# A change to a kernel

A Trainium2 kernel in raw Bass for eight cores. Each change is traced through the code before it is run; then its result is given, and at the end why.

## The inputs

From the reference program:

~~~python
kernel_name = 'mk_adj_seq_d4_adj_r2_3fea8d'
~~~

The reference program's inputs, by name, type and shape, before any split over the cores:

~~~text
x: float32 [8, 1024, 256]
adj: int32 [8, 1024, 1024]
L0_gnn_ln1_g: float32 [256]
L0_gnn_ln1_b: float32 [256]
L0_gnn_ln2_g: float32 [256]
L0_gnn_ln2_b: float32 [256]
L0_gnn_wq: float32 [256, 256]
L0_gnn_bq: float32 [256]
L0_gnn_wk: float32 [256, 256]
L0_gnn_bk: float32 [256]
L0_gnn_wv: float32 [256, 256]
L0_gnn_bv: float32 [256]
L0_gnn_wo: float32 [256, 256]
L0_gnn_bo: float32 [256]
L0_gnn_w1: float32 [256, 1024]
L0_gnn_b1: float32 [1024]
L0_gnn_w2: float32 [1024, 256]
L0_gnn_b2: float32 [256]
L1_gnn_W: float32 [512, 256]
L1_gnn_b: float32 [256]
L1_gnn_gamma: float32 [256]
L1_gnn_beta: float32 [256]
L2_gnn_Wq: float32 [256, 256]
L2_gnn_Wk: float32 [256, 256]
L2_gnn_Wv: float32 [256, 256]
L2_gnn_Wo: float32 [256, 256]
L2_gnn_bo: float32 [256]
L2_gnn_gamma: float32 [256]
L2_gnn_beta: float32 [256]
L3_gnn_Wq: float32 [2, 128, 256]
L3_gnn_bq: float32 [2, 128]
L3_gnn_Wk: float32 [2, 128, 256]
L3_gnn_bk: float32 [2, 128]
L3_gnn_Wc: float32 [2, 256, 256]
L3_gnn_ln_g: float32 [2, 256]
L3_gnn_ln_b: float32 [2, 256]
~~~

## The kernel

This version passes the check below. Parts that the changes do not touch are left out, as marked.

~~~python
import concourse.bass as bass
from concourse import mybir
from contextlib import ExitStack
F32 = mybir.dt.float32
F32R = mybir.dt.float32r
I32 = mybir.dt.int32
ALU = mybir.AluOpType
ACT = mybir.ActivationFunctionType
P = 128
D = 256
DC = D // P
BIG = 1.0e30
# ... lines 13 to 15 left out
class Preload:
    def __init__(self, nc, ctx, N, w1, w2, w_fold, w_dir, gamma, beta, b1, b2):
# ... lines 18 to 23 left out
        self.count = 16 * (3 + len(w_fold) + len(self.rows))
        self.col = ctx.enter_context(nc.sbuf_tensor("mlp_col", [P, 2, DC], F32))
        self.b1_col = ctx.enter_context(nc.sbuf_tensor("mlp_b1_col", [P, b1.shape[0] // P], F32))
        self.b2_row = ctx.enter_context(nc.sbuf_tensor("mlp_b2_row", [P, D], F32))
# ... lines 28 to 43 left out
class FirstNorm:
    def __init__(self, nc, ctx, x, z, tiles):
        def sb(name, shape):
            return ctx.enter_context(nc.sbuf_tensor(f"first_{name}", shape, F32))
        self.x, self.z, self.tiles = x, z, tiles
        self.stats, self.mean_var, self.c = sb("stats", [P, tiles, 6]), sb("mean_var", [P, tiles, 2]), sb("c", [P, 4, tiles])
        self.stats_part, self.stats_done, self.c_part, self.c_done, self.z_done = (
            nc.alloc_semaphore(name=f"first_{n}") for n in ("stats_part", "stats_done", "c_part", "c_done", "z_done"))
# ... lines 52 to 71 left out
class AttentionWeights:
    def __init__(self, nc, ctx, tag, wq, wk, wv, wo, bq, bk, bo, gamma, beta, score_scale, preload=None):
        def sb(name, shape, dt=F32):
            return ctx.enter_context(nc.sbuf_tensor(f"{tag}_{name}", shape, dt))
# ... lines 76 to 89 left out
        self.w_in, self.w_ps, self.w_part = (nc.alloc_semaphore(name=f"{tag}_{n}") for n in ("w_in", "w_ps", "w_part"))
# ... lines 91 to 131 left out
def attention_layers(nc, consts, x_in, x_other, out, stored, mask, xT, qT, v, weights, N):
    T = N // P
    HALF = 512
# ... lines 135 to 149 left out
    with nc.cleanup_on_exit(), ExitStack() as ctx:
        def sb(name, shape, dt=F32):
            return ctx.enter_context(nc.sbuf_tensor(f"att_{name}", shape, dt))
        def pb(name, shape):
            return ctx.enter_context(nc.psum_tensor(f"att_{name}", shape, F32))
        def sem(name):
            return nc.alloc_semaphore(name=f"att_{name}")
# ... lines 157 to 170 left out
        ln_c = [sb(f"ln_c{j}", [P, 4]) for j in range(2)]
        ps_s = [pb(f"ps_s{j}", [P, N]) for j in range(2)]
        ps_t = pb("ps_t", [P, N])
        ps_o = pb("ps_o", [P, HALF])
# ... lines 175 to 239 left out
        def _(act):
# ... lines 241 to 267 left out
            def normalise(g):
                l, t = divmod(g, T)
                act.wait_ge(rstd_done, g + 1)
                act.activation(xs[(l + 1) % 2][:, t, :], y[g % 2][:], ACT.Identity, bias=ln_c[g % 2][:, 2:3],
                               scale=ln_c[g % 2][:, 1:2]).then_inc(normed, 1)
# ... lines 273 to 285 left out
        def _(pe):
            def three(out, l_hi, l_lo, r_hi, r_lo, n, last):
                pe.matmul(out, l_hi, r_hi, start=(n == 0), stop=False)
                pe.matmul(out, l_hi, r_lo, start=False, stop=False)
                return pe.matmul(out, l_lo, r_hi, start=False, stop=(n == last))
# ... lines 291 to 338 left out
            def turn(g):
                if g % T == 0:
                    pe.wait_ge(proj_lo, base[g // T + 1])
                pe.wait_ge(shifted, g + 1)
                for h in range(2):
                    if g > 0:
                        pe.wait_ge(exp_done, 2 * (g - 1) + h + 1)
                    for k in range(h * T // 2, (h + 1) * T // 2):
                        mm = pe.transpose(ps_t[:, k * P:(k + 1) * P], score[g % 2][:, k * P:(k + 1) * P], ident[:])
                    mm.then_inc(turned, 1)
# ... lines 349 to 378 left out
        def _(dve):
# ... lines 380 to 442 left out
            def norm_last(l):
# ... lines 444 to 451 left out
                dve.wait_ge(rstd_part, 3 * g + 2)
                dve.scalar_tensor_tensor(new, row[:], ln_c[g % 2][:, 1:2], w.beta_row[:], ALU.mult, ALU.add).then_inc(last_done, 1)
# ... lines 454 to 486 left out
def direction_layer(nc, tag, consts, nextT, nextQ, nextV, following, x_tok, x_new, adj, mask, adjT, w_parts, bias, gamma, beta, N):
# ... lines 488 to 491 left out
    HALF = 512
    NEXT = TURNED_BEFORE // 2
    with nc.cleanup_on_exit(), ExitStack() as ctx:
        def sb(name, shape, dt=F32):
            return ctx.enter_context(nc.sbuf_tensor(f"{tag}_{name}", shape, dt))
        def pb(name, shape):
            return ctx.enter_context(nc.psum_tensor(f"{tag}_{name}", shape, F32))
        def sem(name):
            return nc.alloc_semaphore(name=f"{tag}_{name}")
# ... lines 501 to 512 left out
        stats, mean_var, ln_c = sb("stats", [P, 6]), sb("mean_var", [P, 2]), sb("ln_c", [P, 4])
        ring = [pb(f"ring{i}", [P, HALF]) for i in range(RING)]
        ps_o = [pb(f"ps_o{i}", [P, 2, HALF]) for i in range(2)]
        names = ("rows_in kind_const_made ones_made proj_full proj_hi proj_lo kind1_made kind2_part kind2_made out_full out_read "
                 "fin_part stats_done rstd_part rstd_done normed new_part new_done mask_made")
        (rows_in, kind_const_made, ones_made, proj_full, proj_hi, proj_lo, kind1_made, kind2_part, kind2_made, out_full, out_read,
         fin_part, stats_done, rstd_part, rstd_done, normed, new_part, new_done, mask_made) = (sem(n) for n in names.split())
        adj_in = [sem(f"adj_in{j}") for j in range(2)]
        mask_in = sem("mask_in")
# ... lines 522 to 549 left out
        def _(pool):
            pool.wait_ge(rows_in, 16 * 3)
            for t in range(T):
                pool.wait_ge(stats_done, t + 1)
                pool.tensor_tensor(ln_c[:, 0:1], mean_var[:, 1:2], small[:, 2:3], ALU.add).then_inc(rstd_part, 1)
                pool.wait_ge(rstd_part, 3 * t + 1)
                pool.tensor_tensor(ln_c[:, 1:2], ln_c[:, 0:1], small[:, 0:1], ALU.pow).then_inc(rstd_part, 1)
                pool.wait_ge(rstd_part, 3 * t + 2)
                pool.tensor_tensor(ln_c[:, 3:4], mean_var[:, 0:1], ln_c[:, 1:2], ALU.mult).then_inc(rstd_part, 1)
                pool.wait_ge(rstd_part, 3 * t + 3)
                pool.tensor_tensor(ln_c[:, 2:3], ln_c[:, 3:4], small[:, 1:2], ALU.mult).then_inc(rstd_done, 1)
                if t < T - 1:
                    pool.wait_ge(normed, t + 1)
                    pool.tensor_tensor(x_new[:, t, :], x_new[:, t, :], gamma_row[:], ALU.mult).then_inc(new_part, 1)
                    pool.wait_ge(new_part, t + 1)
                    pool.tensor_tensor(x_new[:, t, :], x_new[:, t, :], beta_row[:], ALU.add).then_inc(new_done, 1)
        @block.scalar
        def _(act):
            def high(n):
                ps, hi, _ = parts_of(n)
                act.wait_ge(proj_full, n + 1)
                act.activation(hi, ps, ACT.Identity).then_inc(proj_hi, 1)
            def make_kind2(t):
# ... lines 573 to 576 left out
                if t >= 2:
                    act.wait_ge(out_full, t - 1)
                act.activation(kind2[j][:], off[j][:], ACT.Relu, bias=kind_const[:, 1:2], scale=-1.0).then_inc(kind2_made, 1)
            def normalise(t):
                act.wait_ge(rstd_done, t + 1)
                act.activation(x_new[:, t, :], y[:], ACT.Identity, bias=ln_c[:, 2:3], scale=ln_c[:, 1:2]).then_inc(normed, 1)
# ... lines 583 to 596 left out
        def _(pe):
            def three(out, l_hi, l_lo, r_hi, r_lo, n, last):
                pe.matmul(out, l_hi, r_hi, start=(n == 0), stop=False)
                pe.matmul(out, l_hi, r_lo, start=False, stop=False)
                return pe.matmul(out, l_lo, r_hi, start=False, stop=(n == last))
            def turn(n, src, i):
                for c in range(DC):
                    for j in range(2):
                        mm = pe.transpose(ring[n % RING][:, (2 * c + j) * P:(2 * c + j + 1) * P],
                                          src[:, 2 * i + j, c * P:(c + 1) * P], ident[:])
                mm.then_inc(proj_full, 1)
# ... lines 608 to 626 left out
            def aggregate(t):
# ... lines 628 to 639 left out
                mm.then_inc(out_full, 1)
# ... lines 641 to 662 left out
        def _(dve):
# ... lines 664 to 668 left out
            def low(n):
                ps, hi, lo = parts_of(n)
                dve.wait_ge(proj_hi, n + 1)
                dve.tensor_tensor(lo, ps, hi.bitcast(F32), ALU.subtract).then_inc(proj_lo, 1)
            def make_kind1(t):
                j = t % 2
                dve.wait_ge(adj_in[j], 16 * (t // 2 + 1))
                if t >= 2:
                    dve.wait_ge(out_full, t - 1)
                dve.tensor_scalar(kind1[j][:], adj_sb[j][:], 1.0, None, ALU.is_equal).then_inc(kind1_made, 1)
            def finish(t):
                j = t % 2
                dve.wait_ge(out_full, t + 1)
                dve.tensor_scalar(cnt[:], ps_o[j][:, :, D:D + 1], TINY, None, ALU.add).then_inc(fin_part, 1)
# ... lines 683 to 685 left out
                dve.scalar_tensor_tensor(mean1[:], ps_o[j][:, 0, 0:D], inv[:, 0, :], bias_row[:], ALU.mult, ALU.add).then_inc(fin_part, 1)
                dve.wait_ge(fin_part, 5 * t + 3)
                dve.scalar_tensor_tensor(mean12[:], ps_o[j][:, 1, 0:D], inv[:, 1, :], mean1[:], ALU.mult, ALU.add).then_inc(fin_part, 1)
# ... lines 689 to 691 left out
                dve.scalar_tensor_tensor(y[:], mean12[:], 0.0, x_tok[:, t, :], ALU.max, ALU.add).then_inc(out_read, 1)
# ... lines 693 to 695 left out
                dve.bn_aggr(mean_var[:], stats[:]).then_inc(stats_done, 1)
            for n in range(NP):
# ... lines 698 to 700 left out
                if n in MASKS_AT:
                    dve.wait_ge(mask_in, 16)
                    make_mask(dve, mask, EARLY_MASKS + MASKS_AT.index(n)).then_inc(mask_made, 1)
# ... lines 704 to 711 left out
            dve.wait_ge(stats_done, T)
            dve.scalar_tensor_tensor(y[:], y[:], mean_var[:, 0:1], gamma_row[:], ALU.subtract, ALU.mult).then_inc(fin_part, 1)
            low(NP + NEXT - 1)
            dve.wait_ge(fin_part, 5 * T + 1)
            dve.wait_ge(rstd_part, 3 * T - 1)
            dve.scalar_tensor_tensor(x_new[:, T - 1, :], y[:], ln_c[:, 1:2], beta_row[:], ALU.mult, ALU.add).then_inc(new_done, 1)
# ... lines 718 to 726 left out
class HeadsBias:
    def __init__(self, nc, ctx, tag, adj, N):
        def sb(name, shape, dt=F32):
            return ctx.enter_context(nc.sbuf_tensor(f"{tag}_{name}", shape, dt))
# ... lines 731 to 733 left out
        self.bias = [sb(f"bias{j}", [P, N]) for j in range(2)]
        self.adj_in = [nc.alloc_semaphore(name=f"{tag}_adj_in{j}") for j in range(2)]
        self.mask_made, self.edge_made, self.bias_made = (
            nc.alloc_semaphore(name=f"{tag}_{n}") for n in ("mask_made", "edge_made", "bias_made"))
    def load(self, sp, g):
        sp.dma_start(self.bias[g % 2][:].bitcast(I32), self.adj_t[g]).then_inc(self.adj_in[g % 2], 16)
    def make_mask(self, dve, g):
        dve.wait_ge(self.edge_made, 2 * g + 2)
        dve.tensor_scalar(self.bias[g % 2][:], self.bias[g % 2][:].bitcast(I32), 0.0, BIG, ALU.is_le, ALU.mult).then_inc(self.mask_made, 1)
# ... lines 743 to 749 left out
    def make_bias(self, pool, g):
        pool.wait_ge(self.mask_made, g + 1)
        pool.tensor_tensor(self.bias[g % 2][:], self.bias[g % 2][:], self.edges[g % 2][:], ALU.subtract).then_inc(self.bias_made, 1)
# ... lines 753 to 756 left out
def heads_project(nc, tag, consts, x_in, x_tok, qT, kT, q_stack, k_stack, qk_in, v, bias, g1, b1, wq, bq, wk, bk, wv, bv, N):
    T = N // P
    HALF = 512
# ... lines 760 to 766 left out
    with nc.cleanup_on_exit(), ExitStack() as ctx:
        def sb(name, shape, dt=F32):
            return ctx.enter_context(nc.sbuf_tensor(f"{tag}_{name}", shape, dt))
        def sem(name):
            return nc.alloc_semaphore(name=f"{tag}_{name}")
# ... lines 772 to 776 left out
        col = sb("col", [P, 4, DC])
# ... lines 778 to 784 left out
        zT_hi, zT_lo = sb("zT_hi", [P, DC, N], F32R), sb("zT_lo", [P, DC, N], F32R)
        stats, mean_var, ln_c = sb("stats", [P, T, 6]), sb("mean_var", [P, T, 2]), sb("ln_c", [P, 4, T])
# ... lines 787 to 790 left out
        (vec_in, bv_in, ready, vec_turned, col_made, gain_made, wide_made, shift_qk, shift_v, by_dim_made, sum_made, ordered, qk_bias_made, v_bias_made,
         w_scaled, w_high, w_split, full, high, low, stat_part, stats_done, rstd_part, rstd_done, z_done_a, z_done_d) = (sem(n) for n in names.split())
        x_loaded = [sem(f"x_loaded{j}") for j in range(XQ)]
        w_in = [sem(f"w_in{i}") for i in range(3)]
# ... lines 795 to 801 left out
        def _(sp):
            for j in range(XQ):
                part = slice(j * T // XQ, (j + 1) * T // XQ)
# ... lines 805 to 812 left out
            for c in range(DC):
                sp.wait_ge(low, AT["K", c, 1] + 1)
                stack_chunk(sp, k_stack, kT, K_PARTS, qk_in[c], c, slice(0, N))
                sp.wait_ge(low, max(AT["K", c, 1], AT["Q", c, 0]) + 1)
                stack_chunk(sp, q_stack, qT, Q_PARTS, qk_in[c], c, slice(0, EARLY_TILES * P))
        @block.gpsimd
        def _(pool):
            pool.memset(ident[:], 0.0).then_inc(ready, 1)
            for k, value in enumerate((-0.5, -1.0, EPS)):
# ... lines 822 to 825 left out
            for j in range(2):
                half = slice(j * HT, (j + 1) * HT)
                e = [small[:, k:k + 1].to_broadcast([P, HT]) for k in range(3)]
                pool.wait_ge(stats_done, (j + 1) * HT)
                pool.tensor_tensor(ln_c[:, 0, half], mean_var[:, half, 1], e[2], ALU.add).then_inc(rstd_part, 1)
                pool.wait_ge(rstd_part, 3 * j + 1)
                pool.tensor_tensor(ln_c[:, 1, half], ln_c[:, 0, half], e[0], ALU.pow).then_inc(rstd_part, 1)
                pool.wait_ge(rstd_part, 3 * j + 2)
                pool.tensor_tensor(ln_c[:, 3, half], mean_var[:, half, 0], ln_c[:, 1, half], ALU.mult).then_inc(rstd_part, 1)
                pool.wait_ge(rstd_part, 3 * j + 3)
                pool.tensor_tensor(ln_c[:, 2, half], ln_c[:, 3, half], e[1], ALU.mult).then_inc(rstd_done, 1)
            bias.make_bias(pool, 0)
        @block.scalar
        def _(act):
            for i, vector in enumerate((g1, b1, bq, bk)):
                act.dma_start(vec_rows[:, i, :], vector.rearrange("(c p) -> c p", p=P)).then_inc(vec_in, 16)
            def normalise(j):
                act.wait_ge(rstd_done, j + 1)
                for t in range(j * HT, j * HT + HT // 2):
                    act.activation(z[:, t, :], x_tok[:, t, :], ACT.Identity, bias=ln_c[:, 2, t:t + 1],
                                   scale=ln_c[:, 1, t:t + 1]).then_inc(z_done_a, 1)
            normalise(0)
            for n, tile in enumerate(SEQ):
# ... lines 849 to 853 left out
                if tile[0] == "X":
                    ts = slice(2 * tile[1] * P, (2 * tile[1] + 2) * P)
                    act.activation(zT_hi[:, :, ts], ring[n % RING][:].rearrange("p (c n) -> p c n", c=DC), ACT.Identity).then_inc(high, 1)
                else:
# ... lines 858 to 860 left out
                    s = slice(k * HALF, (k + 1) * HALF)
                    act.activation((qT, kT)[kind == "K"][0][:, m, s], ring[n % RING][:], ACT.Identity,
# ... lines 863 to 867 left out
        def _(pe):
            def three(out, l_hi, l_lo, r_hi, r_lo, n, last):
                pe.matmul(out, l_hi, r_hi, start=(n == 0), stop=False)
                pe.matmul(out, l_hi, r_lo, start=False, stop=False)
                return pe.matmul(out, l_lo, r_hi, start=False, stop=(n == last))
            def shift_columns(i):
                pe.wait_ge(col_made, 1)
                pe.wait_ge(w_in[i], 16)
                for m in range(DC):
                    for c in range(DC):
                        mm = pe.matmul(ps_c[:, 8 + i * DC + m:9 + i * DC + m],
                                       w_raw[i][:, c, m * P:(m + 1) * P], col[:, 1, c:c + 1], start=(c == 0), stop=(c == DC - 1))
# ... lines 880 to 884 left out
            def keep_busy(count):
                for i in range(count):
# ... lines 887 to 894 left out
            for n, tile in enumerate(SEQ):
# ... lines 896 to 899 left out
                if kind == "X":
                    pe.wait_ge((z_done_a, z_done_d)[tile[1] % 2], HT // 2 * (tile[1] // 2 + 1))
# ... lines 902 to 905 left out
                elif kind == "V":
# ... lines 907 to 913 left out
                    for r in range(2):
                        t = 2 * tile[1] + r
                        ts = slice(t * P, (t + 1) * P)
                        for c in range(DC):
                            mm = three(ps[:, r * D:(r + 1) * D], zT_hi[:, c, ts], zT_lo[:, c, ts], w_hi[2][:, c, :],
                                       w_lo[2][:, c, :], c, DC - 1)
                else:
# ... lines 921 to 927 left out
                    ws, ts = slice(m * P, (m + 1) * P), slice(k * HALF, (k + 1) * HALF)
                    for c in range(DC):
                        mm = three(ps[:], w_hi[which][:, c, ws], w_lo[which][:, c, ws], zT_hi[:, c, ts], zT_lo[:, c, ts], c, DC - 1)
# ... lines 931 to 939 left out
        def _(dve):
            def statistics(j):
                tiles = range(j * HT, (j + 1) * HT)
                for t in tiles:
                    if t * XQ % T == 0:
                        dve.wait_ge(x_loaded[t * XQ // T], 16)
                    dve.bn_stats(stats[:, t, :], x_tok[:, t, :]).then_inc(stat_part, 1)
                dve.wait_ge(stat_part, (j + 1) * HT)
                for t in tiles:
                    dve.bn_aggr(mean_var[:, t, :], stats[:, t, :]).then_inc(stats_done, 1)
            def normalise(j):
                dve.wait_ge(rstd_done, j + 1)
                for t in range(j * HT + HT // 2, (j + 1) * HT):
                    dve.tensor_scalar(z[:, t, :], x_tok[:, t, :], ln_c[:, 1, t:t + 1], ln_c[:, 2, t:t + 1], ALU.mult, ALU.add)\
                       .then_inc(z_done_d, 1)
            def high_weights(i):
                dve.wait_ge(w_in[i], 16)
                for c in range(DC):
                    dve.tensor_scalar(w_gain[i][:, c, :], w_raw[i][:, c, :], q_gain[:, c:c + 1] if i == 0 else col[:, 0, c:c + 1],
                                      None, ALU.mult).then_inc(w_scaled, 1)
                dve.wait_ge(w_scaled, DC * (1, 0, 2)[i] + DC)
                dve.tensor_copy(by_head(w_hi[i], i), in_heads(w_gain[i])).then_inc(w_high, 1)
            def low_weights(i):
                dve.wait_ge(w_high, (1, 0, 2)[i] + 1)
                dve.tensor_tensor(by_head(w_lo[i], i), in_heads(w_gain[i]), by_head(w_hi[i], i).bitcast(F32), ALU.subtract).then_inc(w_split, 1)
            def sum_columns(i):
                dve.wait_ge(shift_qk, 2 - i)
                dve.tensor_tensor(qk_sum[:, i, :], ps_c[:, 8 + i * DC:8 + (i + 1) * DC], col[:, 2 + i, :], ALU.add).then_inc(sum_made, 1)
            def bias_columns(i):
                dve.wait_ge(ordered, 2 - i)
                dve.tensor_scalar(qk_bias[:, i, :], ps_c[:, 16 + i * DC:16 + (i + 1) * DC], (SCALE, 1.0)[i], None, ALU.mult).then_inc(qk_bias_made, 1)
# ... lines 971 to 974 left out
            dve.tensor_copy(col[:], ps_c[:, 0:4 * DC].rearrange("p (i c) -> p i c", i=4)).then_inc(col_made, 1)
# ... lines 976 to 980 left out
            dve.tensor_scalar(q_gain[:], col[:, 0, :], SCALE, None, ALU.mult).then_inc(gain_made, 1)
            for n, tile in enumerate(SEQ):
# ... lines 983 to 993 left out
                if tile == ("K", 1, 1):
                    low_weights(2)
                    bias_columns(0)
                    for c in range(DC):
                        dve.tensor_copy(shift_wide[:, c, :], col[:, 1, c:c + 1].to_broadcast([P, P])).then_inc(wide_made, 1)
                if tile == ("V", 0):
                    dve.wait_ge(bv_in, 16)
                    dve.wait_ge(shift_v, 1)
                    dve.tensor_tensor(v_bias[:], ps_c[:, D:2 * D], bv_row[:], ALU.add).then_inc(v_bias_made, 1)
# ... lines 1003 to 1007 left out
                if tile[0] == "X":
                    ts = slice(2 * tile[1] * P, (2 * tile[1] + 2) * P)
                    dve.tensor_tensor(zT_lo[:, :, ts], ring[n % RING][:].rearrange("p (c n) -> p c n", c=DC),
                                      zT_hi[:, :, ts].bitcast(F32), ALU.subtract).then_inc(low, 1)
                elif tile[0] == "V":
                    k = tile[1]
                    dve.tensor_tensor(v[:, 2 * k:2 * k + 2, :, :], ring[n % RING][:].rearrange("p (t h d) -> p t h d", t=2, h=H),
                                      v_bias[:].rearrange("p (h d) -> p h d", h=H).unsqueeze(1).to_broadcast([P, 2, H, HD]),
                                      ALU.add).then_inc(low, 1)
                else:
                    kind, m, k = tile
                    s = slice(k * HALF, (k + 1) * HALF)
# ... lines 1020 to 1022 left out
                    dve.scalar_tensor_tensor(lo[:, m, s], ring[n % RING][:], qk_bias[:, int(kind == "K"), m:m + 1],
                                             hi[:, m, s].bitcast(F32), ALU.add, ALU.subtract).then_inc(low, 1)
                if tile == ("Q", 1, 0):
                    bias.make_mask(dve, 0)
def heads_attend(nc, tag, consts, x_res, x_new, qT, kT, q_stack, k_stack, qk_in, v, bias, preload, first_norm, wo, bo, N):
    T = N // P
    HALF = 512
    NG = H // GROUP
    STEPS = T * H
    LAST = STEPS - 1
    with nc.cleanup_on_exit(), ExitStack() as ctx:
        def sb(name, shape, dt=F32):
            return ctx.enter_context(nc.sbuf_tensor(f"{tag}_{name}", shape, dt))
        def pb(name, shape):
            return ctx.enter_context(nc.psum_tensor(f"{tag}_{name}", shape, F32))
        def sem(name):
            return nc.alloc_semaphore(name=f"{tag}_{name}")
# ... lines 1040 to 1051 left out
        ps_t = [pb(f"ps_t{i}", [P, HALF]) for i in range(3)]
        ps_o = pb("ps_o", [P, 2, NG, P])
        TURN_ATT = [H - 1] * (T - 1) + [H - 2]
        slots = []
        for n in range(STEPS):
            g, h = divmod(n, H)
            slots += [("turn", n, 0), ("turn", n, 1)]
            slots += [("raw", g - 1)] * (g > 0 and h == 5) + [("out", g - 2)] * (g > 1 and h == 1) + [("att", g - 1)] * (g > 0 and h == TURN_ATT[g])
        slots += [("out", T - 2), ("raw", T - 1), ("att", T - 1), ("out", T - 1)]
        slot_at = {use: i for i, use in enumerate(slots)}
        def bank(*use):
            return ps_t[slot_at[use] % len(ps_t)]
        names = ("w_in w_part w_split score_full taken exp_done turned evac_a evac_d "
                 "group_out raw_done raw_turned inv_done att_done attT_full attT_high attT_low wo_full x_done res_ready")
        (w_in, w_part, w_split, score_full, taken, exp_done, turned, evac_a, evac_d,
         group_out, raw_done, raw_turned, inv_done, att_done, attT_full, attT_high, attT_low, wo_full, x_done, res_ready) = (sem(n) for n in names.split())
        block = ctx.enter_context(nc.Block())
        @block.sync
        def _(sp):
            for c in range(DC):
                stack_chunk(sp, q_stack, qT, Q_PARTS, qk_in[DC], c, slice(EARLY_TILES * P, N))
# ... lines 1073 to 1081 left out
        def _(pool):
            bias.make_bias(pool, 1)
            pool.wait_ge(w_in, 16 * 2)
            pool.tensor_tensor(x_res[:], x_res[:], bo_row[:].unsqueeze(1).to_broadcast([P, T, D]), ALU.add).then_inc(res_ready, 1)
# ... lines 1086 to 1088 left out
            pool.tensor_tensor(wo_lo[:], wo_raw[:], wo_hi[:].bitcast(F32), ALU.subtract).then_inc(w_split, 1)
# ... lines 1090 to 1093 left out
        def _(act):
            def exps(n):
# ... lines 1096 to 1099 left out
                act.activation(prob[n % 2][:], score[n % 3][:], ACT.Exp, bias=row_min[n % 3][:], scale=-1.0,
                               accum_out=sums[g % 3][:, h:h + 1]).then_inc(exp_done, 1)
            def evacuate(n):
                act.wait_ge(turned, 2 * n + 1)
                act.activation(probT[n // GROUP % 2][:, n % GROUP, 0:T // 2, :],
                               bank("turn", n, 0)[:].rearrange("p (t n) -> p t n", n=P), ACT.Copy).then_inc(evac_a, 1)
            def raw_out(g):
                act.wait_ge(group_out, g + 1)
                act.activation(outT[:], ps_o[:, g % 2, :, :], ACT.Copy).then_inc(raw_done, 1)
            def att_high(g):
                act.wait_ge(attT_full, g + 1)
                act.activation(attT_hi[:], bank("att", g)[:, 0:D].rearrange("p (c n) -> p c n", c=DC), ACT.Identity)\
# ... lines 1112 to 1131 left out
        def _(pe):
            def three(out, l_hi, l_lo, r_hi, r_lo, n, last):
                pe.matmul(out, l_hi, r_hi, start=(n == 0), stop=False)
                pe.matmul(out, l_hi, r_lo, start=False, stop=False)
                return pe.matmul(out, l_lo, r_hi, start=False, stop=(n == last))
            def scores(n):
# ... lines 1138 to 1144 left out
                for k in range(2):
                    mm = pe.matmul(ps_s[n % 2][:, k * HALF:(k + 1) * HALF], q_stack[:, h, g * P:(g + 1) * P],
                                   k_stack[:, h, k * HALF:(k + 1) * HALF], start=True, stop=True)
                mm.then_inc(score_full, 1)
            def wait_free(*use):
# ... lines 1150 to 1152 left out
                last = slots[i - len(ps_t)]
                if last[0] == "turn":
                    pe.wait_ge((evac_a, evac_d)[last[2]], last[1] + 1)
                elif last[0] == "raw":
                    pe.wait_ge(att_done, last[1] + 1)
                elif last[0] == "att":
                    pe.wait_ge(attT_low, last[1] + 1)
                else:
                    pe.wait_ge(x_done, last[1] + 1)
            def turn(n):
                pe.wait_ge(exp_done, n + 1)
                for k in range(2):
                    wait_free("turn", n, k)
                    for c in range(T // 2):
                        at = k * HALF + c * P
                        mm = pe.transpose(bank("turn", n, k)[:, c * P:(c + 1) * P], prob[n % 2][:, at:at + P], ident[:])
                    mm.then_inc(turned, 1)
            def weigh(m):
# ... lines 1171 to 1175 left out
                for c in range(T):
                    for r in range(GROUP):
                        mm = pe.matmul(ps_o[HD * r:HD * r + HD, g % 2, hg, :], v[:, c, hg * GROUP + r, :],
# ... lines 1179 to 1194 left out
            def project(g):
                pe.wait_ge(attT_low, g + 1)
                wait_free("out", g)
                for c in range(DC):
                    mm = three(bank("out", g)[:, 0:D], attT_hi[:, c, :], attT_lo[:, c, :], wo_hi[:, c, :], wo_lo[:, c, :], c, DC - 1)
# ... lines 1200 to 1202 left out
            for n in range(STEPS):
# ... lines 1204 to 1206 left out
                turn(n)
# ... lines 1208 to 1223 left out
        def _(dve):
            def take(n):
# ... lines 1226 to 1231 left out
                dve.tensor_tensor_reduce(score[n % 3][:], ps_s[n % 2][:], bias.bias[g % 2][:], 1.0, 3.0e38, ALU.add, ALU.min,
                                         row_min[n % 3][:]).then_inc(taken, 1)
            def evacuate(n):
                dve.wait_ge(turned, 2 * n + 2)
                dve.tensor_copy(probT[n // GROUP % 2][:, n % GROUP, T // 2:T, :],
                                bank("turn", n, 1)[:].rearrange("p (t n) -> p t n", n=P)).then_inc(evac_d, 1)
            def average(g):
# ... lines 1239 to 1242 left out
                dve.tensor_tensor(att[:], bank("raw", g)[:, 0:D].rearrange("p (h d) -> p h d", h=H),
                                  inv[:].to_broadcast([P, H, HD]), ALU.mult).then_inc(att_done, 1)
            def att_low(g):
                dve.wait_ge(attT_high, g + 1)
                dve.tensor_tensor(attT_lo[:], bank("att", g)[:, 0:D].rearrange("p (c n) -> p c n", c=DC),
                                  attT_hi[:].bitcast(F32), ALU.subtract).then_inc(attT_low, 1)
            def add_residual(g):
                dve.wait_ge(wo_full, g + 1)
                dve.wait_ge(res_ready, 1)
                dve.tensor_tensor(x_new[:, g, :], bank("out", g)[:, 0:D], x_res[:, g, :], ALU.add).then_inc(x_done, 1)
            take(0)
            take(1)
            for n in range(STEPS):
                g, h = divmod(n, H)
                if n + 2 < STEPS:
                    take(n + 2)
                if g > 1 and h == 0:
                    att_low(g - 2)
                if n == LAST:
                    att_low(T - 2)
                evacuate(n)
                if g > 0 and h == 5:
                    average(g - 1)
                if g > 1 and h == 1:
                    add_residual(g - 2)
                if h == 2 and g < T - 1:
                    bias.make_mask(dve, g + 1)
                if g == T - 2 and h >= H // 2 and h - H // 2 < first_norm.tiles:
                    dve.wait_ge(x_done, h - H // 2 + 1)
                    first_norm.statistics(dve, h - H // 2)
                if g == T - 1 and h == 0:
                    first_norm.aggregate(dve)
            add_residual(T - 2)
            average(T - 1)
            att_low(T - 1)
            add_residual(T - 1)
FW = 4 * D
FT = FW // P
def mlp_layer(nc, tag, consts, x_tok, x_out, preload, following, w_dir_parts, adj, N):
    HALF = 512
    CT = HALF // P
    NC = N // HALF
    with nc.cleanup_on_exit(), ExitStack() as ctx:
        def sb(name, shape, dt=F32):
            return ctx.enter_context(nc.sbuf_tensor(f"{tag}_{name}", shape, dt))
        def pb(name, shape):
            return ctx.enter_context(nc.psum_tensor(f"{tag}_{name}", shape, F32))
        def sem(name):
            return nc.alloc_semaphore(name=f"{tag}_{name}")
        ident, small = consts
        w1_raw, w2_raw, col, b1_col, b2_row = preload.w1, preload.w2, preload.col, preload.b1_col, preload.b2_row
        w1_hi, w1_lo = sb("w1_hi", [P, DC, FW], F32R), sb("w1_lo", [P, DC, FW], F32R)
        w2_hi, w2_lo = sb("w2_hi", [P, FT, D], F32R), sb("w2_lo", [P, FT, D], F32R)
        x_c, x_new = ([x[:, c * CT:(c + 1) * CT, :] for c in range(NC)] for x in (x_tok, x_out))
        z = sb("z", [P, CT, D])
# ... lines 1298 to 1321 stand in the diff
        def _(pool):
            half, minus, eps = (small[:, k:k + 1].to_broadcast([P, CT]) for k in range(3))
            def norm_consts(c):
                pool.wait_ge(stats_done, c * CT)
                pool.tensor_tensor(ln_c[:, 0, :], mean_var[:, :, 1], eps, ALU.add).then_inc(rstd_part, 1)
                pool.wait_ge(rstd_part, 3 * c - 2)
                pool.tensor_tensor(ln_c[:, 1, :], ln_c[:, 0, :], half, ALU.pow).then_inc(rstd_part, 1)
                pool.wait_ge(rstd_part, 3 * c - 1)
                pool.tensor_tensor(ln_c[:, 3, :], mean_var[:, :, 0], ln_c[:, 1, :], ALU.mult).then_inc(rstd_part, 1)
                pool.wait_ge(rstd_part, 3 * c)
# ... lines 1332 to 1338 stand in the diff
            for c in range(1, NC):
                norm_consts(c)
                residual(c)
        @block.scalar
        def _(act):
            def split_high(c):
                for d in range(DC):
                    act.wait_ge(z_full, DC * c + d + 1)
                    act.activation(zT_hi[:, d, :], ps_z[:, d, :], ACT.Identity, bias=col[:, 1, d:d + 1],
                                   scale=col[:, 0, d:d + 1]).then_inc(zT_high, 1)
            act.wait_ge(preload.loaded, preload.count)
# ... lines 1350 to 1356 stand in the diff
                    act.wait_ge(h_full, n + 1)
                    if n >= 2:
                        act.wait_ge(h_low, n - 1)
# ... lines 1360 to 1372 stand in the diff
                pe.matmul(out, l_hi, r_hi, start=(n == 0), stop=False)
                pe.matmul(out, l_hi, r_lo, start=False, stop=False)
                return pe.matmul(out, l_lo, r_hi, start=False, stop=(n == last))
# ... lines 1376 to 1382 stand in the diff
                    mm.then_inc(z_full, 1)
            turn(0)
            following.tensor(pe, ps_f)
            for c in range(NC):
                pe.wait_ge(zT_low, DC * (c + 1))
                for f in range(FT):
                    n = FT * c + f
                    if c == 0 and f * P % (FW // 2) == 0:
                        pe.wait_ge(w1_split, f * P // (FW // 2) + 1)
                    if n >= 2:
                        pe.wait_ge(h_gelu, n - 1)
                    s = slice(f * P, (f + 1) * P)
# ... lines 1395 to 1405 stand in the diff
                    s = slice(t * P, (t + 1) * P)
# ... lines 1407 to 1413 stand in the diff
            def split_low(c):
                for d in range(DC):
                    n = DC * c + d
                    dve.wait_ge(zT_high, n + 1)
                    if c > 0:
                        dve.wait_ge(zT_low, n - DC + 1)
                    dve.tensor_scalar(zT[:, d, :], ps_z[:, d, :], col[:, 0, d:d + 1], col[:, 1, d:d + 1], ALU.mult, ALU.add)\
                       .then_inc(zT_made, 1)
                    dve.wait_ge(zT_made, n + 1)
                    dve.tensor_tensor(zT_lo[:, d, :], zT[:, d, :], zT_hi[:, d, :].bitcast(F32), ALU.subtract).then_inc(zT_low, 1)
            def low_w1(k):
                dve.wait_ge(w1_high, k + 1)
                dve.tensor_tensor(w1_lo[:, :, w1_half[k]], w1_raw[:, :, w1_half[k]], w1_hi[:, :, w1_half[k]].bitcast(F32), ALU.subtract)\
                   .then_inc(w1_split, 1)
            dve.wait_ge(preload.loaded, preload.count)
# ... lines 1429 to 1443 stand in the diff
                    n = FT * c + f
                    if f % 2:
# ... lines 1446 to 1458 stand in the diff
                        following.vector(dve, 0, ps_f)
                    if c == 0 and t == 2:
                        following.vector(dve, 1)
                    if c == 0 and t == 3:
                        following.vector(dve, 2)
                    if last and t == 0:
                        dve.tensor_copy(w_dir_parts[0][:], preload.w_dir).then_inc(w_part, 1)
                    if last and t == 1:
                        dve.wait_ge(w_part, 1)
                        dve.tensor_tensor(w_dir_parts[1][:], preload.w_dir, w_dir_parts[0][:].bitcast(F32), ALU.subtract).then_inc(w_part, 1)
                    if last and 2 * t < EARLY_MASKS:
                        dve.wait_ge(mask_in[t], 16)
                        for m in (2 * t, 2 * t + 1):
                            make_mask(dve, preload.mask, m).then_inc(mask_made, 1)
def graph_net(nc, x, adj, adj_turned, ln1_g, ln1_b, ln2_g, ln2_b, wq0, bq0, wk0, bk0, wv0, bv0, wo0, bo0, w1, b1, w2, b2,
              w_dir, b_dir, gamma1, beta1, wq2, wk2, wv2, wo2, bo2, gamma2, beta2, wq3, bq3, wk3, bk3, wc3, gamma3, beta3,
              out):
    B, N, _ = x.shape
    out_stored = nc.alloc_semaphore(name="out_stored")
    T = N // P
    L, _, F = wq3.shape
    with ExitStack() as tokens:
        x_a, x_b = (tokens.enter_context(nc.sbuf_tensor(f"x_{n}", [P, T, D], F32)) for n in "ab")
        consts = [tokens.enter_context(nc.sbuf_tensor(n, [P, w], F32)) for n, w in (("ident", P), ("small", 3))]
        preload = Preload(nc, tokens, N, w1, w2, (wq2, wk2, wv2, wo2), w_dir, ln2_g, ln2_b, b1, b2)
        with ExitStack() as heads:
            qT, kT = (preload.parts(i, N) for i in range(2))
            q_stack = heads.enter_context(nc.sbuf_tensor("q_stack", [PARTS * HD, H, N], F32R))
            k_stack = heads.enter_context(nc.sbuf_tensor("k_stack", [PARTS * HD, H, N], F32R))
            v = heads.enter_context(nc.sbuf_tensor("v_heads", [P, T, H, HD], F32))
            qk_in = [nc.alloc_semaphore(name=f"qk_in{c}") for c in range(DC + 1)]
            bias = HeadsBias(nc, heads, "bias", adj, N)
            first_norm = FirstNorm(nc, heads, x_b, x_a, T // 2)
            heads_project(nc, "proj", consts, x, x_a, qT, kT, q_stack, k_stack, qk_in, v, bias, ln1_g, ln1_b, wq0, bq0, wk0, bk0, wv0, bv0, N)
            heads_attend(nc, "heads", consts, x_a, x_b, qT, kT, q_stack, k_stack, qk_in, v, bias, preload, first_norm, wo0, bo0, N)
        fold = AttentionWeights(nc, tokens, "fold_w", wq2, wk2, wv2, wo2, None, None, bo2, gamma2, beta2, float(D) ** -0.5, preload)
        w_dir_parts = [tokens.enter_context(nc.sbuf_tensor(f"w_dir_{part}", [P, 2, DC, D], F32R)) for part in ("hi", "lo")]
        mlp_layer(nc, "mlp", consts, x_b, x_a, preload, fold, w_dir_parts, adj, N)
        xT, qT = ([tokens.enter_context(nc.sbuf_tensor(f"{n}T_{part}", [P, DC, N], F32R)) for part in ("hi", "lo")] for n in "xq")
        v = [tokens.enter_context(nc.sbuf_tensor(f"v_{part}", [P, T, DV], F32R)) for part in ("hi", "lo")]
        direction_layer(nc, "dir", consts, xT, qT, v, fold, x_a, x_b, adj, preload.mask, adj_turned, w_dir_parts, b_dir, gamma1, beta1, N)
        last = [AttentionWeights(nc, tokens, f"att{k}_w", wq3[k], wk3[k], wc3[k], None, bq3[k], bk3[k], None, gamma3[k],
                                 beta3[k], float(F) ** -0.5) for k in range(L)]
        attention_layers(nc, consts, x_b, x_a, out, out_stored, preload.mask, xT, qT, v, [fold] + last, N)
# ... lines 1503 to 1513 left out
def kernel(**inputs):
# ... lines 1515 to 1518 left out
    B, N, _ = adj.shape
# ... lines 1520 to 1532 left out
~~~

## The check

Each version is built for the chip and then run in the instruction-level simulator with its race detector on. The run must end, and the outputs must be finite and agree with the reference within bounds. A version can fail by a data race, a semaphore race, a deadlock, NaN or inf, wrong values, a read of memory that it has not written, or a refusal by the build. The simulator fills memory that was never written with NaN and refuses most reads of bytes that still belong to an earlier tile.

## Change 1, to the kernel above

~~~diff
--- before.py
+++ after.py
@@ -1298,24 +1298,25 @@
         zT = sb("zT", [P, DC, HALF])
         zT_hi, zT_lo = sb("zT_hi", [P, DC, HALF], F32R), sb("zT_lo", [P, DC, HALF], F32R)
         h = [sb(f"h{i}", [P, HALF]) for i in range(2)]
-        h_hi, h_lo = sb("h_hi", [P, FT, HALF], F32R), sb("h_lo", [P, FT, HALF], F32R)
+        h_hi, h_lo = sb("h_hi", [P, NC * FT, HALF], F32R), sb("h_lo", [P, NC * FT, HALF], F32R)
         stats, mean_var, ln_c = sb("stats", [P, CT, 6]), sb("mean_var", [P, CT, 2]), sb("ln_c", [P, 4, CT])
         ps_z = pb("ps_z", [P, DC, HALF])
         ps_h = [pb(f"ps_h{i}", [P, HALF]) for i in range(2)]
         ps_o = [pb(f"ps_o{i}", [P, HALF]) for i in range(2)]
         ps_f = [pb(f"ps_f{i}", [P, HALF]) for i in range(2)]
+        w2_half = [slice(k * FT // 2, (k + 1) * FT // 2) for k in range(2)]
         w1_half = [slice(k * FW // 2, (k + 1) * FW // 2) for k in range(2)]
         names = ("w_part w1_high w1_split w2_high w2_split z_full zT_made zT_high zT_low h_full h_gelu h_high_a h_high_d h_low "
-                 "stat_part stats_done rstd_part rstd_done z_done res_done out_full x_done mask_made")
+                 "stat_part stats_done rstd_part rstd_done z_done_a z_done_d res_done out_full x_done mask_made")
         (w_part, w1_high, w1_split, w2_high, w2_split, z_full, zT_made, zT_high, zT_low, h_full, h_gelu, h_high_a, h_high_d, h_low,
-         stat_part, stats_done, rstd_part, rstd_done, z_done, res_done, out_full, x_done, mask_made) = (sem(n) for n in names.split())
+         stat_part, stats_done, rstd_part, rstd_done, z_done_a, z_done_d, res_done, out_full, x_done, mask_made) = (sem(n) for n in names.split())
         mask_in = [sem(f"mask_in{i}") for i in range(EARLY_MASKS // 2)]
         adj_t = adj[0].rearrange("(t p) m -> p t m", p=P)
         block = ctx.enter_context(nc.Block())
         @block.sync
         def _(sp):
             following.sync(sp)
-            for i, (split, count) in enumerate(((w1_split, 2), (w2_split, 1), (following.w_ps, 2))):
+            for i, (split, count) in enumerate(((w1_split, 2), (w2_split, 2), (following.w_ps, 2))):
                 sp.wait_ge(split, count)
                 sp.dma_start(preload.mask[:, 2 * i:2 * i + 2, :].bitcast(I32), adj_t[:, 2 * i:2 * i + 2, :]).then_inc(mask_in[i], 16)
         @block.gpsimd
@@ -1332,7 +1333,8 @@
                 pool.tensor_tensor(ln_c[:, 2, :], ln_c[:, 3, :], minus, ALU.mult).then_inc(rstd_done, 1)
             def residual(c):
                 if c > 0:
-                    pool.wait_ge(z_done, CT * c)
+                    pool.wait_ge(z_done_a, CT // 2 * c)
+                    pool.wait_ge(z_done_d, CT // 2 * c)
                 pool.tensor_tensor(x_c[c], x_c[c], b2_row[:].unsqueeze(1).to_broadcast([P, CT, D]), ALU.add).then_inc(res_done, 1)
             pool.wait_ge(h_low, 1)
             residual(0)
@@ -1350,7 +1352,6 @@
             act.activation(w1_hi[:, :, w1_half[0]], w1_raw[:, :, w1_half[0]], ACT.Identity).then_inc(w1_high, 1)
             split_high(0)
             act.activation(w1_hi[:, :, w1_half[1]], w1_raw[:, :, w1_half[1]], ACT.Identity).then_inc(w1_high, 1)
-            act.activation(w2_hi[:], w2_raw, ACT.Identity).then_inc(w2_high, 1)
             for c in range(NC):
                 for f in range(FT):
                     n = FT * c + f
@@ -1360,13 +1361,17 @@
                     act.activation(h[f % 2][:], ps_h[f % 2][:], ACT.Gelu, bias=b1_col[:, f:f + 1]).then_inc(h_gelu, 1)
                     if f % 2:
                         act.wait_ge(h_gelu, n + 1)
-                        act.activation(h_hi[:, f, :], h[f % 2][:], ACT.Identity).then_inc(h_high_a, 1)
-                if c + 1 < NC:
-                    act.wait_ge(rstd_done, c + 1)
-                    for t in range(CT):
-                        act.activation(z[:, t, :], x_c[c + 1][:, t, :], ACT.Identity, bias=ln_c[:, 2, t:t + 1],
-                                       scale=ln_c[:, 1, t:t + 1]).then_inc(z_done, 1)
-                    split_high(c + 1)
+                        act.activation(h_hi[:, n, :], h[f % 2][:], ACT.Identity).then_inc(h_high_a, 1)
+                    if c + 1 < NC and f == 3:
+                        act.wait_ge(rstd_done, c + 1)
+                        for t in range(CT // 2):
+                            act.activation(z[:, t, :], x_c[c + 1][:, t, :], ACT.Identity, bias=ln_c[:, 2, t:t + 1],
+                                           scale=ln_c[:, 1, t:t + 1]).then_inc(z_done_a, 1)
+                    if c + 1 < NC and f == 6:
+                        split_high(c + 1)
+                    if c == NC - 1 and f in (1, 3):
+                        k = f // 2
+                        act.activation(w2_hi[:, w2_half[k], :], w2_raw[:, w2_half[k], :], ACT.Identity).then_inc(w2_high, 1)
         @block.tensor
         def _(pe):
             def three(out, l_hi, l_lo, r_hi, r_lo, n, last):
@@ -1376,7 +1381,9 @@
             def turn(c):
                 src = z if c else x_new[0]
                 if c > 0:
-                    pe.wait_ge(z_done, CT * c)
+                    pe.wait_ge(z_done_a, CT // 2 * c)
+                    pe.wait_ge(z_done_d, CT // 2 * c)
+                    pe.wait_ge(zT_low, DC * c)
                 for d in range(DC):
                     for t in range(CT):
                         mm = pe.transpose(ps_z[:, d, t * P:(t + 1) * P], src[:, t, d * P:(d + 1) * P], ident[:])
@@ -1395,11 +1402,11 @@
                     for d in range(DC):
                         mm = three(ps_h[f % 2][:], w1_hi[:, d, s], w1_lo[:, d, s], zT_hi[:, d, :], zT_lo[:, d, :], d, DC - 1)
                     mm.then_inc(h_full, 1)
-                if c == 0:
-                    pe.wait_ge(w2_split, 1)
+                    if f == 5 and c + 1 < NC:
+                        turn(c + 1)
+            pe.wait_ge(w2_split, 2)
+            for c in range(NC):
                 for t in range(CT):
-                    if t == 1 and c + 1 < NC:
-                        turn(c + 1)
                     n = CT * c + t
                     if n >= 2:
                         pe.wait_ge(x_done, n - 1)
@@ -1407,7 +1414,7 @@
                     for f in range(FT):
                         if t == 0:
                             pe.wait_ge(h_low, FT * c + f + 1)
-                        mm = three(ps_o[t % 2][:, 0:D], h_hi[:, f, s], h_lo[:, f, s], w2_hi[:, f, :], w2_lo[:, f, :], f, FT - 1)
+                        mm = three(ps_o[t % 2][:, 0:D], h_hi[:, FT * c + f, s], h_lo[:, FT * c + f, s], w2_hi[:, f, :], w2_lo[:, f, :], f, FT - 1)
                     mm.then_inc(out_full, 1)
         @block.vector
         def _(dve):
@@ -1429,15 +1436,13 @@
             low_w1(0)
             split_low(0)
             low_w1(1)
-            dve.wait_ge(w2_high, 1)
-            dve.tensor_tensor(w2_lo[:], w2_raw, w2_hi[:].bitcast(F32), ALU.subtract).then_inc(w2_split, 1)
             for c in range(NC):
                 last = c == NC - 1
                 for f in range(FT):
-                    if not last and f in (2, 3):
-                        for t in range((f - 2) * CT // 2, (f - 1) * CT // 2):
+                    if not last and f in (1, 2):
+                        for t in range((f - 1) * CT // 2, f * CT // 2):
                             dve.bn_stats(stats[:, t, :], x_c[c + 1][:, t, :]).then_inc(stat_part, 1)
-                    if not last and f == 4:
+                    if not last and f == 2:
                         dve.wait_ge(stat_part, (c + 1) * CT)
                         for t in range(CT):
                             dve.bn_aggr(mean_var[:, t, :], stats[:, t, :]).then_inc(stats_done, 1)
@@ -1446,13 +1451,25 @@
                         dve.wait_ge(h_high_a, n // 2 + 1)
                     else:
                         dve.wait_ge(h_gelu, n + 1)
-                        dve.tensor_copy(h_hi[:, f, :], h[f % 2][:]).then_inc(h_high_d, 1)
+                        dve.tensor_copy(h_hi[:, n, :], h[f % 2][:]).then_inc(h_high_d, 1)
                         dve.wait_ge(h_high_d, n // 2 + 1)
-                    dve.tensor_tensor(h_lo[:, f, :], h[f % 2][:], h_hi[:, f, :].bitcast(F32), ALU.subtract).then_inc(h_low, 1)
+                    dve.tensor_tensor(h_lo[:, n, :], h[f % 2][:], h_hi[:, n, :].bitcast(F32), ALU.subtract).then_inc(h_low, 1)
+                    if not last and f == 4:
+                        dve.wait_ge(rstd_done, c + 1)
+                        for t in range(CT // 2, CT):
+                            dve.tensor_scalar(z[:, t, :], x_c[c + 1][:, t, :], ln_c[:, 1, t:t + 1], ln_c[:, 2, t:t + 1], ALU.mult, ALU.add)\
+                               .then_inc(z_done_d, 1)
+                    if not last and f == 6:
+                        split_low(c + 1)
+                    if last and f in (2, 4):
+                        k = f // 2 - 1
+                        dve.wait_ge(w2_high, k + 1)
+                        dve.tensor_tensor(w2_lo[:, w2_half[k], :], w2_raw[:, w2_half[k], :], w2_hi[:, w2_half[k], :].bitcast(F32), ALU.subtract)\
+                           .then_inc(w2_split, 1)
+            for c in range(NC):
+                last = c == NC - 1
                 dve.wait_ge(res_done, c + 1)
                 for t in range(CT):
-                    if t == 1 and not last:
-                        split_low(c + 1)
                     dve.wait_ge(out_full, CT * c + t + 1)
                     dve.tensor_tensor(x_new[c][:, t, :], ps_o[t % 2][:, 0:D], x_c[c][:, t, :], ALU.add).then_inc(x_done, 1)
                     if c == 0 and t == 1:
~~~

### Trace

1. The diff, hunk by hunk.
 - Allocation: `h_hi`, `h_lo` go from FT to NC * FT slabs. `w2_half` is new. `z_done` splits into `z_done_a` and `z_done_d`.
 - Sync: the second mask load waits for `w2_split` 2 in place of 1.
 - GpSimd: `residual(c)` waits on both new semaphores.
 - ScalarE: the whole `w2_hi` copy leaves the preamble and returns in halves in the last chunk at f = 1, 3. `h_hi` is indexed by n. Half of z is written at f == 3, and `split_high(c + 1)` moves to f == 6.
 - TensorE: `turn` gains two waits and a `zT_low` wait, and moves to just after f == 5. The output products become a second loop over c, behind `w2_split` 2.
 - VectorE: statistics move to f = 1, 2. The second half of z is written at f == 4, `split_low(c + 1)` moves to f == 6, and `w2_lo` is made in halves. The residual adds form a second loop.

2. Sizes. `heads_attend` covers N with two HALF pieces of 512, so N = 1024, NC = 2, CT = 4, DC = 2, FW = 1024 and FT = 8. `h_hi` and `h_lo` grow from 16 KiB to 32 KiB per partition each, 32 KiB more in all. The Trainium skill gives about 208 KiB usable per partition. Some of the allocations inside `Preload` and `AttentionWeights` are in left-out lines, so the total cannot be formed. The printed gates, which load mask tiles only after `w1_split`, `w2_split` and `w_ps`, suggest that the mask reuses the raw weights' bytes. No overflow is shown.

3. `residual(1)` waits `z_done_a` 2 and `z_done_d` 2. ScalarE writes t = 0, 1 and VectorE t = 2, 3, each with one increment, so both counts are met exactly once all reads of `x_c[1]` for z are done. The statistics reads come earlier: `norm_consts(1)` waits `stats_done` 4 before `rstd_done`. This closes.

4. Could the new z placement deadlock? VectorE issues `bn_stats` at f = 1 and f = 2, and `bn_aggr` at f = 2, before its f = 2 low part. GpSimd needs `h_low` 1 for `residual(0)`, which VectorE gives at f = 0, then forms `rstd_done` 1. ScalarE at f = 3 has needed only `h_low` 2, and then waits `rstd_done` 1. VectorE at f = 4 needs `h_gelu` 5, which ScalarE gives after its z half. TensorE's f = 5 needs `h_gelu` 4, then `turn(1)` needs both z counts. Everything is ahead of its waiter, so no cycle appears.

5. `ps_z` reuse in `turn(1)`: `pe.wait_ge(zT_low, DC * c)` means 2. VectorE reached `zT_low` 2 only after `zT_high` 2 and after its own reads of `ps_z`, so both engines have left the banks. z is ordered by the two counts. This closes.

6. Overwriting `zT_hi` is the next question: who still reads chunk 0's copy when `split_high(1)` runs? The buffer is one set, `sb("zT_hi", [P, DC, HALF], F32R)`, and `split_high` writes `zT_hi[:, d, :]` for either chunk. Its only wait is `act.wait_ge(z_full, DC * c + d + 1)`, that is 3 and 4.
 TensorE's order for c = 0 is now f = 0..5, `turn(1)`, f = 6, f = 7. `z_full` 3 and 4 come from `turn(1)`, so they cover only f = 0..5.
 ScalarE reaches `split_high(1)` in its f = 6 trip, after `act.wait_ge(h_full, n + 1)` with n = 6, so `h_full` 7. That covers f = 6 as well.
 The f = 7 products remain: `three(ps_h[f % 2][:], w1_hi[:, d, s], w1_lo[:, d, s], zT_hi[:, d, :], zT_lo[:, d, :], ...)` for d = 0, 1. Their completion is `h_full` 8, and ScalarE waits for that only in the f = 7 trip, after the overwrite.

7. Does some wait push f = 7 before the overwrite, or push the overwrite before f = 7? TensorE at n = 7 waits `h_gelu` 6, given by f = 5's Gelu. It waits on no `zT_high`, and an order the other way would be wrong data in any case. ScalarE's f = 6 Gelu waits `h_low` 5 besides, which comes from VectorE's f = 4 and says nothing of f = 7. The printed loop body between `s = slice(f * P, (f + 1) * P)` and `mm.then_inc(h_full, 1)` holds no further wait. So ScalarE's write of `zT_hi[:, 0, :]` and TensorE's f = 7 reads of it are ordered by nothing. The Trainium skill's overview calls unsynced concurrent access to the same memory by two engines a real hazard, since each has its own instruction stream.

8. `zT_lo` has the same exposure. VectorE calls `split_low(1)` after its f = 6 low part. Its waits are `zT_high` 3 and 4, `zT_low` 1 and 2, and `zT_made`. None implies `h_full` 8, so the write of `zT_lo[:, d, :]` is also unordered with f = 7's reads. In the version before, `turn(1)` followed the whole f loop on TensorE, and its `z_full` then covered f = 7; the move takes that cover away.

9. The remaining places. `w2_lo` halves wait `w2_high` 1 and 2, given by ScalarE at c = 1, f = 1 and 3, ahead of VectorE's f = 2 and 4; each half is disjoint. `w2_split` 2 gates TensorE's second loop and the mask load. `h_hi` slab n is written by one engine and read after `h_low` n + 1, up to n = 15, and NC * FT = 16 slabs hold it. Output products alternate `ps_o` banks with `x_done` n - 1. `res_done` c + 1 is met by GpSimd before either add loop. No further fault shows here.

10. Weighing: the space total is open but not shown to fail, and no deadlock was found. The unordered overwrite of `zT_hi` by ScalarE against TensorE's f = 7 of chunk 0, joined by `zT_lo`, lacks an ordering edge on every schedule. A race detector should report it before any value check. The forecast is a data race.

Verdict before the run: it fails with a data race (chance of passing: 4 in 100).

### Result

The version failed with a data race.

~~~text
RaceCondition: Single-core race (core 0)
WRITE(mlp_zT_hi) without proper synchronization with prior op READ(mlp_zT_hi) which is PE instruction #1465, but this WRITE is only synchronized with PE instructions through #1462.
Prior Instruction I-3183 :  PE Matmult out=[dt.float32@mlp_ps_h1_set:[[512, 128], [1, 512]]] in=[dt.float32r@mlp_zT_hi_set:[[1024, 128], [1, 512]], dt.float32r@mlp_w1_lo_set+896:[[2048, 128], [1, 128]]] start_tensor_calc=False stop_tensor_calc=False tile_size=(128, 128) tile_position=(0, 0) 
Current Instruction I-3058 : ACT Activation wait:S[mlp_z_full]>=3 out=[dt.float32r@mlp_zT_hi_set:[[1024, 128], [1, 512]]] in=[dt.float32@mlp_ps_z_set:[[1024, 128], [1, 512]], dt.float32@mlp_col_set+2:[[4, 128], [1, 1]], dt.float32@mlp_col_set:[[4, 128], [1, 1]], 0] func=ActivationFunctionType.Identity  update:S[mlp_zT_high]++1
~~~

## Trying a fix

Step 6 found this fault. The reported WRITE is the `split_high(1)` activation waiting `mlp_z_full` >= 3, which orders it only through PE #1462. The READ, PE #1465, is an f = 7 product of chunk 0 using `zT_hi` and `w1_lo`, covered by `h_full` 8.

~~~diff
--- before.py
+++ after.py
@@ -1369,4 +1369,5 @@
                                            scale=ln_c[:, 1, t:t + 1]).then_inc(z_done_a, 1)
                     if c + 1 < NC and f == 6:
+                        act.wait_ge(h_full, FT * (c + 1))
                         split_high(c + 1)
                     if c == NC - 1 and f in (1, 3):
~~~

`h_full` 8 puts chunk 0's last products before ScalarE's writes, and `zT_high` 3 carries that order to VectorE's `zT_lo` writes. No cycle arises: TensorE's f = 7 needs only `h_gelu` 6 and the already met waits of `turn(1)`. The failing version reached the simulator, so space seems to fit. What remains is a later race that this one hid, perhaps involving left-out lines of `following`; that risk looks small. Chance of passing: 90 in 100.

The patched version passed the check.

The run confirms that the wait closes the reported race, and no second failure appears behind it; the patched version was not run on a chip. The patch cures the fault by holding ScalarE's overwrite, and VectorE's behind it, until f = 7 is done, giving up that overlap; `turn(1)` after f = 7 would also order them. The try says of the `mlp_z_full` wait "which orders it only through PE #1462", but ScalarE's earlier wait for `h_full` 7 reaches that instruction.

## Why change 1 failed

The rule is the one that step 7 cites: unsynchronised access by two engines to the same memory is a real hazard. A chip could therefore read chunk 1's values in f = 7, depending on timing; not run.

Before the change, `turn(1)` followed the whole f loop on TensorE, and the skill page on TensorE says matmuls complete in program order, so its `z_full` covered f = 7. ScalarE too had gone through every trip's `h_full` wait before it called `split_high(1)`.

The trace in hindsight. The forecast was right, and by the reported pair. Steps 6 and 7 decided it and hold. Step 8's second exposure, `zT_lo`, follows from the printed waits, though the message names only `zT_hi`; in the patched version the new wait reaches it through `zT_high` 3. Step 2's remark that the mask reuses the raw weights' bytes was a guess at left-out lines. Its open space total is settled: the patched version builds with the same allocations. That pass also bears out, in the simulator, the closures of steps 3, 4, 5 and 9.

To carry over. When a refill of a single buffer is moved into the loop that still reads it, find the last read in the reader's new order and check that some count the writer waits for comes after that read.
